# A change to a kernel

A Trainium2 kernel in Tile for eight cores. Each change is traced through the code before it is run; then its result is given, and at the end why.

## The inputs

From the reference program:

~~~python
kernel_name = 'mk_decoder_postln_d1_seqx_r2_5411ae'
~~~

The reference program's inputs, by name, type and shape, before any split over the cores:

~~~text
x: bfloat16 [8, 512, 512]
ctx_768: bfloat16 [8, 512, 384]
L0_attn_ln_gamma: bfloat16 [512]
L0_attn_ln_beta: bfloat16 [512]
L0_attn_w_qkv: bfloat16 [512, 3072]
L0_attn_w_out: bfloat16 [1024, 512]
L0_attn_log_temp: bfloat16 [1]
L0_xattn_Wq: bfloat16 [512, 512]
L0_xattn_bq: bfloat16 [512]
L0_xattn_Wk: bfloat16 [384, 512]
L0_xattn_bk: bfloat16 [512]
L0_xattn_Wv: bfloat16 [384, 512]
L0_xattn_bv: bfloat16 [512]
L0_xattn_Wo: bfloat16 [512, 512]
L0_xattn_bo: bfloat16 [512]
L0_ffn_W_fc: bfloat16 [2048, 512]
L0_ffn_b_fc: bfloat16 [2048]
L0_ffn_A_fc: bfloat16 [16, 512]
L0_ffn_B_fc: bfloat16 [2048, 16]
L0_ffn_W_proj: bfloat16 [512, 2048]
L0_ffn_b_proj: bfloat16 [512]
L0_ffn_A_proj: bfloat16 [16, 2048]
L0_ffn_B_proj: bfloat16 [512, 16]
~~~

## The kernel

This version passes the check below.

~~~python
from concourse import mybir
import concourse.bass as bass
from concourse.masks import make_identity
from concourse.replica_groups import get_cc_xor_peer_info
F32 = mybir.dt.float32
BF = mybir.dt.bfloat16
F16 = mybir.dt.float16
I32 = mybir.dt.int32
A = mybir.AluOpType
AF = mybir.ActivationFunctionType
AX = mybir.AxisListType
RG = [list(range(8))]
NCORE = ("core_a", "core_b", "hbm")
OFF = 1536.0
POTC = float.fromhex("0x1.fffffcp+0") / 127.0
def input_shard_spec():
    return {
        "x": (NCORE, None, None),
        "ctx_768": (NCORE, None, None),
        "L0_ffn_W_fc": (NCORE, None),
        "L0_ffn_B_fc": (NCORE, None),
        "L0_ffn_W_proj": (None, NCORE),
        "L0_ffn_A_proj": (None, NCORE),
    }
def kernel(tc, ins, outs):
    nc = tc.nc
    V, S, G, PE, SP = nc.vector, nc.scalar, nc.gpsimd, nc.tensor, nc.sync
    out = outs[0]
    import contextlib
    with contextlib.ExitStack() as es:
        P = es.enter_context(tc.sbuf_pool(name="const", bufs=1))
        W = es.enter_context(tc.sbuf_pool(name="work", bufs=2))
        psA = es.enter_context(tc.psum_pool(name="psA", bufs=2))
        psB = es.enter_context(tc.psum_pool(name="psB", bufs=4))
        def pa(dt=F32, shape=(128, 2, 512)):
            return psA.tile(list(shape), dt, name="pa", tag="pa")
        def pb(dt=F32, shape=(128, 512)):
            return psB.tile(list(shape), dt, name="pb", tag="pb")
        def const(shape, dt, name):
            return P.tile(shape, dt, name=name)
        idf = const([128, 128], F32, "idf")
        make_identity(nc, idf[:])
        idb = const([128, 128], BF, "idb")
        idh = const([128, 128], F16, "idh")
        G.tensor_copy(idb[:], idf[:])
        G.tensor_copy(idh[:], idf[:])
        ones = const([128, 128], BF, "ones")
        V.memset(ones[:], 1.0)
        c129 = const([128, 1], BF, "c129")
        V.memset(c129[:], 129.0)
        eps = const([128, 1], F32, "eps")
        V.memset(eps[:], 1e-5)
        mhalf = const([128, 4], F32, "mhalf")
        V.memset(mhalf[:], -0.5)
        S.preload_act_table_set("natural_log_exp_and_others")
        xs = const([128, 4, 512], BF, "xs")
        SP.dma_start(out=xs[:], in_=ins["x"][0].rearrange("(t p) d -> p t d", p=128))
        gbr = const([8, 128], BF, "gbr")
        S.dma_start(out=gbr[0:4, :], in_=ins["L0_attn_ln_gamma"].rearrange("(k p) -> k p", p=128))
        S.dma_start(out=gbr[4:8, :], in_=ins["L0_attn_ln_beta"].rearrange("(k p) -> k p", p=128))
        lt = const([128, 1], BF, "lt")
        S.dma_start(out=lt[:], in_=ins["L0_attn_log_temp"][:].partition_broadcast(128))
        AR = es.enter_context(tc.tile_pool(name="arena", bufs=1))
        def at(kb, shape, dt, name):
            return AR.tile(shape, dt, name=name, offset=int(kb * 1024))
        wqkv = at(0, [128, 4, 3072], BF, "wqkv")
        wv_ = ins["L0_attn_w_qkv"].rearrange("(k p) n -> p k n", p=128)
        pid = SP.partition_id()
        wsl = at(116, [128, 4, 384], BF, "wsl")
        SP.dma_start(out=wsl[:], in_=wv_[:, :, bass.ds(pid * 384, 384)])
        for c in range(3):
            SP.dma_start(out=wqkv[:, :, c * 1024:(c + 1) * 1024], in_=wv_[:, :, c * 1024:(c + 1) * 1024])
        raw = [at(24 + 16 * i, [128, 8, 512], F32, f"raw{i}") for i in range(3)]
        wout = at(112, [128, 8, 512], BF, "wout")
        def sc(name, n=1):
            return const([128, n], F32, name)
        def pot(dst, src, mul=None):
            if mul is not None:
                V.tensor_scalar(dst, src, mul, 1e-8, A.mult, A.max)
                V.tensor_scalar(dst, dst, POTC, None, A.mult)
            else:
                V.tensor_scalar(dst, src, 1e-8, POTC, A.max, A.mult)
            V.tensor_scalar(dst.bitcast(I32), dst.bitcast(I32), 0x7F800000, None, A.bitwise_and)
        def warm(p, n, rhs=None):
            for _ in range(n):
                mm = PE.matmul(p, lhsT=idb[:], rhs=xs[:, 0, :] if rhs is None else rhs, start=True, stop=True)
                if rhs is None:
                    tc.keep_in_program_order(mm)
        nbar = [0]
        def xpart(src, k, name):
            dst = sc(name, k)
            p = pa(F32, (128, 8, 128)) if k > 4 else pb(F32, (128, 4, 128))
            for i in range(k):
                PE.matmul(p[:, i, :], lhsT=src[:, i:i + 1].to_broadcast([128, 128]), rhs=idf[:], start=True, stop=True)
            V.tensor_reduce(dst[:], p[:, 0:k, :], AX.X, A.max)
            return dst
        def gmax(src, k, nwarm=0):
            nbar[0] += 1
            nm = f"gm{nbar[0]}"
            mine = xpart(src, k, nm + "m")
            if nwarm:
                warm(pb()[:], nwarm)
            ev = const([128, 8, k], F32, nm + "e")
            with tc.collective(replica_groups=RG, shared_outs=[ev[:]], sems=1) as cc:
                (recv,) = cc.sems
                cc.remote_dma_broadcast_einops(ev[:], mine[:], remote_sem=recv, repeat="R p f -> S p R f")
                cc.wait_inc(recv, 16, acquire=[ev[:]])
            dst = sc(nm, k)
            V.tensor_reduce(dst[:], ev[:].rearrange("p r k -> p k r"), AX.X, A.max)
            return dst
        junk = const([128, 2048], BF, "junk")
        def absmax(dst, src, eng=None):
            V.tensor_reduce(dst, src, AX.XY if len(src.shape) == 3 else AX.X, A.max, apply_absolute_value=True)
        def posmax(dst, src):
            V.tensor_scalar(junk[:, 0:src.free_size()], src, 1.0, 0.0, A.mult, A.max, accum_out=dst)
        def ln_stats(src, tag, tiles, act=False):
            n = len(tiles)
            st = W.tile([128, n, 6], F32, name="st", tag=f"st{n}")
            mv = const([128, n, 2], F32, tag + "mv")
            rs = const([128, n], F32, tag + "rs")
            for i, t in enumerate(tiles):
                V.bn_stats(st[:, i, :], src(t))
                V.bn_aggr(mv[:, i, :], st[:, i, :])
            if act:
                S.activation(rs[:], mv[:, :, 1], AF.Ln, bias=eps[:])
                S.activation(rs[:], rs[:], AF.Exp, scale=-0.5)
            else:
                G.tensor_scalar(rs[:], mv[:, :, 1], 1e-5, None, A.add)
                G.tensor_tensor(rs[:], rs[:], mhalf[:, 0:n], A.pow)
            return rs, mv[:, :, 0]
        pg = pb(BF, (128, 8))
        PE.transpose(pg[:], gbr[:], idb[0:8, 0:8])
        gcol = const([128, 8], F32, "gcol")
        V.tensor_copy(gcol[:], pg[:])
        gm_ = sc("gm_", 2)
        V.tensor_reduce(gm_[:], gcol[:].rearrange("p (a k) -> p a k", a=2), AX.X, A.max, apply_absolute_value=True)
        gmx = xpart(gm_, 2, "gmx")
        gsc = sc("gsc", 2)
        pot(gsc[:], gmx[:])
        V.tensor_scalar(gsc[:], gsc[:], 12582912.0, None, A.mult)
        for i in range(2):
            V.tensor_scalar(gcol[:, 4 * i:4 * i + 4], gcol[:, 4 * i:4 * i + 4], gsc[:, i:i + 1], gsc[:, i:i + 1], A.add, A.subtract)
        xh = at(104, [128, 4, 512], F32, "xh")
        for t in range(4):
            rs, mu = ln_stats(lambda t: xs[:, t, :], f"ln0{t}", [t], act=True)
            last = V.tensor_scalar(xh[:, t, :], xs[:, t, :], mu, rs[:], A.subtract, A.mult)
        loc = sc("loc", 2)
        with tc.issue_after(last.ins):
            absmax(loc[:, 1:2], wsl[:])
        h = at(96, [128, 4, 512], F32, "h")
        hm = sc("hm", 4)
        for k in range(4):
            p = pb()
            for t in range(4):
                PE.transpose(p[:, t * 128:(t + 1) * 128], xh[:, t, k * 128:(k + 1) * 128], idf[:])
            S.activation(h[:, k, :], p[:], AF.Identity, bias=gcol[:, 4 + k:5 + k], scale=gcol[:, k:k + 1])
            absmax(hm[:, k:k + 1], h[:, k, :])
        V.tensor_reduce(loc[:, 0:1], hm[:], AX.X, A.max)
        g0 = gmax(loc, 2, 10)
        s_hw = sc("s_hw", 2)
        pot(s_hw[:], g0[:, 0:2])
        s_h, s_w = s_hw[:, 0:1], s_hw[:, 1:2]
        i_hw = sc("i_hw", 2)
        V.reciprocal(i_hw[:], s_hw[:])
        i_h = i_hw[:, 0:1]
        bigw = sc("bigw")
        V.tensor_scalar(bigw[:], s_w, 12582912.0, None, A.mult)
        wosl = at(119, [128, 512], BF, "wosl")
        G.tensor_copy(wosl[0:1, 0:1], s_h[0:1])
        first = SP.dma_start(out=wosl[:], in_=ins["L0_attn_w_out"][bass.ds(pid * 128, 128), :])
        with tc.issue_after(first.ins):
            wfc = const([128, 2, 512], BF, "wfc")
            SP.dma_start(out=wfc[:], in_=ins["L0_ffn_W_fc"].rearrange("(t p) i -> p t i", p=128))
            wpj = const([128, 4, 256], BF, "wpj")
            SP.dma_start(out=wpj[:], in_=ins["L0_ffn_W_proj"].rearrange("(t p) f -> p t f", p=128))
            ctx = const([128, 4, 384], BF, "ctx")
            SP.dma_start(out=ctx[:], in_=ins["ctx_768"][0].rearrange("(t p) d -> p t d", p=128))
            Wk = const([128, 3, 512], BF, "Wk")
            Wv = const([128, 3, 512], BF, "Wv")
            Wq = const([128, 4, 512], BF, "Wq")
            Wo = const([128, 4, 512], BF, "Wo")
            for t, n in ((Wk, "Wk"), (Wv, "Wv"), (Wq, "Wq"), (Wo, "Wo")):
                SP.dma_start(out=t[:], in_=ins["L0_xattn_" + n].rearrange("(k p) n -> p k n", p=128))
            afc = const([16, 512], BF, "afc")
            SP.dma_start(out=afc[:], in_=ins["L0_ffn_A_fc"][:])
            apj = const([16, 256], BF, "apj")
            SP.dma_start(out=apj[:], in_=ins["L0_ffn_A_proj"][:])
            bfc = const([128, 2, 16], BF, "bfc")
            SP.dma_start(out=bfc[:], in_=ins["L0_ffn_B_fc"].rearrange("(t p) r -> p t r", p=128))
            bpj = const([128, 4, 16], BF, "bpj")
            SP.dma_start(out=bpj[:], in_=ins["L0_ffn_B_proj"].rearrange("(t p) r -> p t r", p=128))
            def colvec(name, nt, tag):
                t = const([128, nt], BF, tag)
                with nc.allow_non_contiguous_dma(reason="small bias vectors"):
                    SP.dma_start(out=t[:], in_=ins[name].rearrange("(t p) -> p t", p=128))
                return t, const([128, nt], F32, tag + "f")
            bqb, bqf = colvec("L0_xattn_bq", 4, "bq")
            bkb, bkf = colvec("L0_xattn_bk", 4, "bk")
            bvb, _ = colvec("L0_xattn_bv", 4, "bv")
            bfcb, bfcf = colvec("L0_ffn_b_fc", 16, "bfcv")
            bob = const([128, 512], BF, "bob")
            bpb = const([128, 512], BF, "bpb")
            SP.dma_start(out=bob[:], in_=ins["L0_xattn_bo"][:].partition_broadcast(128))
            SP.dma_start(out=bpb[:], in_=ins["L0_ffn_b_proj"][:].partition_broadcast(128))
        hT = at(112, [128, 4, 512], BF, "hT")
        for k in range(4):
            t16 = W.tile([128, 512], F16, name="h16", tag="t16")
            V.tensor_scalar(t16[:], h[:, k, :], i_h, OFF - 0.5 + 2.0 ** -9, A.mult, A.add)
            V.tensor_scalar(hT[:, k, :], t16[:], OFF, None, A.subtract)
        def transpose4(src, ident, nk, post):
            for k in range(nk):
                p = pb(BF, (128, 512))
                for t in range(4):
                    PE.transpose(p[:, t * 128:(t + 1) * 128], src[:, t, k * 128:(k + 1) * 128], ident[:])
                post(k, p)
        one = sc("one")
        V.memset(one[:], 1.0)
        nbigw = sc("nbigw")
        V.tensor_scalar(nbigw[:], bigw[:], -1.0, None, A.mult)
        for c in range(6):
            for k in range(4):
                wsl_ = wqkv[:, k, c * 512:(c + 1) * 512]
                if c < 4:
                    V.tensor_scalar(wsl_, wsl_, bigw[:], nbigw[:], A.add, A.add)
                else:
                    jk = junk[:].bitcast(F32)[:, (k % 2) * 512:(k % 2) * 512 + 512]
                    G.tensor_scalar(jk, wsl_, one[:], bigw[:], A.mult, A.add)
                    G.tensor_scalar(wsl_, jk, one[:], nbigw[:], A.mult, A.add)
        rm = sc("rm", 12)
        for i in (0, 1):
            for j in range(0, 8, 2):
                p = pa()
                for u in range(2):
                    c0 = i * 1024 + (j + u) * 128
                    for k in range(4):
                        PE.matmul(p[:, u, :], lhsT=wqkv[:, k, c0:c0 + 128], rhs=hT[:, k, :], start=k == 0, stop=k == 3)
                S.activation(raw[i][:, j:j + 2, :], p[:], AF.Identity)
                absmax(rm[:, i * 4 + j // 2:i * 4 + j // 2 + 1], raw[i][:, j:j + 2, :])
        for t in range(4):
            p = pa()
            for u in range(2):
                c0 = 2048 + u * 512
                for k in range(4):
                    PE.matmul(p[:, u, :], lhsT=hT[:, k, t * 128:(t + 1) * 128], rhs=wqkv[:, k, c0:c0 + 512], start=k == 0, stop=k == 3)
            S.activation(raw[2][:, 2 * t:2 * t + 2, :], p[:], AF.Identity)
            absmax(rm[:, 8 + t:9 + t], raw[2][:, 2 * t:2 * t + 2, :])
        rml = sc("rml", 4)
        absmax(rml[:, 1:2], wosl[:])
        absmax(rml[:, 2:3], wfc[:])
        absmax(rml[:, 3:4], wpj[:])
        V.tensor_reduce(rml[:, 0:1], rm[:], AX.X, A.max)
        g1 = gmax(rml, 4)
        s_q = sc("s_q")
        pot(s_q[:], g1[:, 0:1], s_h)
        i_q = sc("i_q")
        V.reciprocal(i_q[:], s_q[:])
        c1 = sc("c1")
        V.tensor_tensor(c1[:], s_h, i_q[:], A.mult)
        QT = at(72, [128, 8, 512], BF, "QT")
        KT = at(80, [128, 8, 512], BF, "KT")
        VV = at(88, [128, 8, 512], BF, "VV")
        offt = const([128, 1], F32, "offt")
        V.memset(offt[:], OFF - 0.5 + 2.0 ** -11)
        for j in range(8):
            for i, dst in ((0, QT), (1, KT)):
                t16 = W.tile([128, 512], F16, name="t16", tag=f"q16{i}")
                e = V if j == 0 else G
                e.tensor_scalar(t16[:], raw[i][:, j, :], c1[:], offt[:], A.mult, A.add)
                e.tensor_scalar(dst[:, j, :], t16[:], 1.0, -OFF, A.mult, A.add)
        for j in range(0, 8, 2):
            t16 = W.tile([128, 2, 512], F16, name="v16", tag="v16")
            G.tensor_scalar(t16[:], raw[2][:, j:j + 2, :], c1[:], offt[:], A.mult, A.add)
            G.tensor_scalar(VV[:, j:j + 2, :], t16[:], 1.0, -OFF, A.mult, A.add)
        s_wo = sc("s_wo")
        pot(s_wo[:], g1[:, 1:2])
        i_wo = sc("i_wo")
        V.reciprocal(i_wo[:], s_wo[:])
        nbo = sc("nbo")
        V.tensor_scalar(nbo[:], s_wo[:], -OFF, None, A.mult)
        SP.dma_start(out=wout[:], in_=ins["L0_attn_w_out"].rearrange("(k p) n -> p k n", p=128))
        offr = sc("offr")
        V.memset(offr[:], OFF)
        for f, b in ((bqf, bqb), (bkf, bkb), (bfcf, bfcb)):
            G.tensor_copy(f[:], b[:])
        tmp = sc("tmp")
        S.activation(tmp[:], lt[:], AF.Exp)
        tmi = const([128, 1], I32, "tmi")
        V.tensor_scalar(tmi[:], tmp[:], 4096.0, -0.4999, A.mult, A.add)
        V.tensor_copy(tmp[:], tmi[:])
        dsc = sc("dsc")
        V.tensor_tensor(dsc[:], s_q[:], s_q[:], A.mult)
        V.tensor_scalar(dsc[:], dsc[:], tmp[:], 32.0 / 4096.0, A.mult, A.mult)
        Y = [at(16 * g, [128, 4, 4, 512], F16, f"Y{g}") for g in range(4)]
        ym = sc("ym", 16)
        for hp in range(8):
            g, hh = divmod(2 * hp, 4)
            for mt in range(4):
                pt = pa()
                for e in range(2):
                    o = e * 64
                    PE.matmul(pt[:, e, :], lhsT=KT[o:o + 64, hp, mt * 128:(mt + 1) * 128], rhs=QT[o:o + 64, hp, :], start=True, stop=True)
                S.activation(Y[g][:, hh:hh + 2, mt, :], pt[:], AF.Identity, scale=1.0 / 32.0)
            for e in range(2):
                yi = Y[g][:, hh + e, :, :].rearrange("p m n -> p (m n)").bitcast(I32)
                ab = W.tile([128, 1024], I32, name="ab", tag="ab")
                V.tensor_scalar(ab[:], yi, 0x7FFF7FFF, None, A.bitwise_and)
                posmax(ym[:, 2 * hp + e:2 * hp + e + 1], ab[:].bitcast(F16))
        ctxT = at(104, [128, 3, 512], BF, "ctxT")
        transpose4(ctx, idb, 3, lambda k, p: S.activation(ctxT[:, k, :], p[:], AF.Identity))
        KX = const([128, 4, 512], BF, "KX")
        VX = const([128, 4, 512], BF, "VX")
        for j in range(4):
            p = pb()
            for k in range(3):
                PE.matmul(p[:], lhsT=Wk[:, k, j * 128:(j + 1) * 128], rhs=ctxT[:, k, :], start=k == 0, stop=k == 2)
            S.activation(KX[:, j, :], p[:], AF.Identity, bias=bkf[:, j:j + 1])
            p = pb()
            for k in range(3):
                PE.matmul(p[:], lhsT=ctxT[:, k, j * 128:(j + 1) * 128], rhs=Wv[:, k, :], start=k == 0, stop=k == 2)
            S.activation(VX[:, j, :], p[:], AF.Identity)
        bx = const([128, 512], F32, "bx")
        p = pb()
        for k in range(4):
            PE.matmul(p[:], lhsT=bvb[:, k:k + 1].to_broadcast([128, 128]), rhs=Wo[:, k, :], start=k == 0, stop=False)
        PE.matmul(p[:], lhsT=ones[0:1, :], rhs=bob[0:1, :], start=False, stop=True)
        S.activation(bx[:], p[:], AF.Identity)
        yml = sc("yml")
        V.tensor_reduce(yml[:], ym[:], AX.X, A.max)
        g2 = gmax(yml, 1)
        s_d = sc("s_d")
        pot(s_d[:], g2[:], dsc[:])
        i_d = sc("i_d")
        V.reciprocal(i_d[:], s_d[:])
        c3 = sc("c3")
        V.tensor_tensor(c3[:], dsc[:], i_d[:], A.mult)
        eb = sc("eb")
        V.tensor_scalar(eb[:], s_d[:], -(OFF + 127.0), None, A.mult)
        pc = pb(F32, (128, 8))
        for j in range(8):
            for mt in range(4):
                PE.matmul(pc[:, j:j + 1], lhsT=VV[:, 2 * mt + j // 4, (j % 4) * 128:(j % 4) * 128 + 128], rhs=c129[:], start=mt == 0, stop=mt == 3)
        ncor = sc("ncor", 8)
        V.tensor_scalar(ncor[:], pc[:], -1.0, None, A.mult)
        am = sc("am", 16)
        EB = [y[:].bitcast(BF) for y in Y]
        sums = {}
        def expo(i):
            g, hh = divmod(i, 4)
            ps = sums[i] = pb(F32, (128, 4))
            yv = Y[g][:, hh, :, :].rearrange("p m n -> p (m n)")
            ev_ = EB[g][:, hh, :, :]
            (G if i >= 2 else V).tensor_scalar(yv, yv, c3[:], offt[:], A.mult, A.add)
            S.activation(ev_.rearrange("p m n -> p (m n)"), yv, AF.Exp, bias=eb[:], scale=s_d[:])
            for nt in range(4):
                for mt in range(4):
                    PE.matmul(ps[:, nt:nt + 1], lhsT=ev_[:, mt, nt * 128:(nt + 1) * 128], rhs=ones[:, 0:1], start=mt == 0, stop=mt == 3)
        def norm(i):
            g, hh = divmod(i, 4)
            rnb = W.tile([128, 4], BF, name="rnb", tag="rnb")
            with nc.allow_low_precision("softmax reciprocal in bf16"):
                V.reciprocal(rnb[:], sums[i][:])
            p = pb()
            for c in range(4):
                PE.matmul(p[:, c * 128:(c + 1) * 128], lhsT=rnb[:, c:c + 1].to_broadcast([128, 128]), rhs=idb[:], start=True, stop=True)
            rb = W.tile([128, 512], BF, name="rb", tag="rb")
            r = S.activation(rb[:], p[:], AF.Identity)
            ev_ = EB[g][:, hh, :, :]
            (G if i in (9, 11, 13) else V).tensor_tensor(ev_, ev_, rb[:].unsqueeze(1).to_broadcast([128, 4, 512]), A.mult)
            return r
        def amax(i):
            posmax(am[:, i:i + 1], EB[i // 4][:, i % 4, :, :].rearrange("p m n -> p (m n)"))
        for i in range(16):
            expo(i)
            if i:
                norm(i - 1)
            if i > 1:
                amax(i - 2)
        last_r = norm(15)
        amax(14)
        amax(15)
        with tc.issue_after(last_r.ins):
            for k in range(0, 8, 2):
                t16 = W.tile([128, 2, 512], F16, name="w16", tag="v16")
                S.activation(t16[:], wout[:, k:k + 2, :], AF.Identity, bias=offr[:], scale=i_wo[:])
                S.activation(wout[:, k:k + 2, :], t16[:], AF.Identity, bias=nbo[:], scale=s_wo[:])
        aml = sc("aml")
        V.tensor_reduce(aml[:], am[:], AX.X, A.max)
        g3 = gmax(aml, 1)
        s_a = sc("s_a")
        pot(s_a[:], g3[:])
        i_a = sc("i_a")
        V.reciprocal(i_a[:], s_a[:])
        aoff = sc("aoff")
        V.memset(aoff[:], 128.5 + 2.0 ** -10)
        O = at(96, [128, 8, 512], F32, "O")
        om = sc("om", 8)
        for hp in range(8):
            g, hh = divmod(2 * hp, 4)
            for e in range(2):
                ev_ = EB[g][:, hh + e, :, :].rearrange("p m n -> p (m n)")
                k = "VVPAVVPVAVPVVAPV"[2 * hp + e]
                if k == "P":
                    G.tensor_scalar(ev_, ev_, i_a[:], aoff[:], A.mult, A.add)
                elif k == "A":
                    S.activation(ev_, ev_, AF.Identity, bias=aoff[:], scale=i_a[:])
                else:
                    V.tensor_scalar(ev_, ev_, i_a[:], aoff[:], A.mult, A.add)
            p = pb()
            for mt in range(4):
                for e in range(2):
                    hd = (2 * hp + e) * 64
                    PE.matmul(p[e * 64:e * 64 + 64, :], lhsT=VV[:, 2 * mt + hd // 512, hd % 512:hd % 512 + 64], rhs=EB[g][:, hh + e, mt, :], start=mt == 0, stop=mt == 3)
            S.activation(O[:, hp, :], p[:], AF.Identity, bias=ncor[:, hp:hp + 1])
            absmax(om[:, hp:hp + 1], O[:, hp, :])
        oml = sc("oml")
        V.tensor_reduce(oml[:], om[:], AX.X, A.max)
        g4 = gmax(oml, 1, 9)
        s_aq = sc("s_aq")
        V.tensor_tensor(s_aq[:], s_a[:], s_q[:], A.mult)
        s_o = sc("s_o")
        pot(s_o[:], g4[:], s_aq[:])
        i_o = sc("i_o")
        V.reciprocal(i_o[:], s_o[:])
        c5 = sc("c5")
        V.tensor_tensor(c5[:], s_aq[:], i_o[:], A.mult)
        OB = at(64, [128, 8, 512], BF, "OB")
        for j in range(0, 8, 2):
            t16 = W.tile([128, 2, 512], F16, name="o16", tag="v16")
            if j < 4:
                V.tensor_scalar(t16[:], O[:, j:j + 2, :], c5[:], offt[:], A.mult, A.add)
                V.tensor_scalar(OB[:, j:j + 2, :], t16[:], 1.0, -OFF, A.mult, A.add)
            else:
                S.activation(t16[:], O[:, j:j + 2, :], AF.Identity, bias=offt[:], scale=c5[:])
                (V if j < 6 else G).tensor_scalar(OB[:, j:j + 2, :], t16[:], 1.0, -OFF, A.mult, A.add)
        pm = sc("pm", 4)
        pp = [pa(), pa()]
        def oproj(t, k):
            return PE.matmul(pp[t // 2][:, t % 2, :], lhsT=OB[:, k, t * 128:(t + 1) * 128], rhs=wout[:, k, :], start=k == 0, stop=k == 7)
        for k in range(8):
            for t in range(2):
                oproj(t, k)
        for t in range(2, 4):
            for k in range(8):
                last_o = oproj(t, k)
        for t in range(4):
            absmax(pm[:, t:t + 1], pp[t // 2][:, t % 2, :])
        fsc = sc("fsc", 2)
        V.tensor_scalar(fsc[:], g1[:, 2:4], 1.0 / 127.0, None, A.mult)
        fin = sc("fin", 2)
        V.reciprocal(fin[:], fsc[:])
        fin2 = sc("fin2", 2)
        V.tensor_scalar(fin2[:], fin[:], 2.0, None, A.mult)
        fnb = sc("fnb", 2)
        V.tensor_scalar(fnb[:], fsc[:], -OFF, None, A.mult)
        wfc16 = wfc[:].bitcast(F16)
        G.tensor_scalar(wfc16, wfc[:], fin[:, 0:1], offr[:], A.mult, A.add)
        wpj16 = wpj[:].bitcast(F16)
        G.tensor_scalar(wpj16, wpj[:], fin[:, 1:2], offr[:], A.mult, A.add)
        with tc.issue_after(last_o.ins):
            p = pb(BF, (128, 1024))
            for t in range(2):
                PE.transpose(p[0:16, t * 128:(t + 1) * 128], bfc[:, t, :], idb[:])
            for t in range(4):
                PE.transpose(p[0:16, 256 + t * 128:256 + (t + 1) * 128], bpj[:, t, :], idb[:])
            bfcT = const([16, 256], BF, "bfcT")
            bpjT = const([16, 512], BF, "bpjT")
            V.tensor_scalar(bfcT[:], p[0:16, 0:256], fin2[0:16, 0:1], None, A.mult)
            V.tensor_scalar(bpjT[:], p[0:16, 256:768], fin2[0:16, 1:2], None, A.mult)
            wfT = const([128, 4, 256], BF, "wfT")
            wpT = const([128, 2, 512], BF, "wpT")
            for i2 in range(2):
                p = pb(F32, (128, 2, 256))
                for i in range(2):
                    ib = i2 * 2 + i
                    PE.matmul(p[:, i, :], lhsT=afc[:, ib * 128:(ib + 1) * 128], rhs=bfcT[:], start=i == 0, stop=False, skip_group_check=True)
                    for t in range(2):
                        PE.matmul(p[:, i, t * 128:(t + 1) * 128], lhsT=wfc16[:, t, ib * 128:(ib + 1) * 128], rhs=idh[:], start=False, stop=True, skip_group_check=True)
                S.activation(wfT[:, i2 * 2:i2 * 2 + 2, :], p[:], AF.Identity, bias=fnb[:, 0:1], scale=fsc[:, 0:1])
            for fb in range(2):
                p = pb()
                PE.matmul(p[:], lhsT=apj[:, fb * 128:(fb + 1) * 128], rhs=bpjT[:], start=True, stop=False, skip_group_check=True)
                for t in range(4):
                    PE.matmul(p[:, t * 128:(t + 1) * 128], lhsT=wpj16[:, t, fb * 128:(fb + 1) * 128], rhs=idh[:], start=False, stop=True, skip_group_check=True)
                S.activation(wpT[:, fb, :], p[:], AF.Identity, bias=fnb[:, 1:2], scale=fsc[:, 1:2])
        pml = sc("pml")
        V.tensor_reduce(pml[:], pm[:], AX.X, A.max)
        g5 = gmax(pml, 1)
        s_y = sc("s_y")
        pot(s_y[:], g5[:], s_o[:])
        i_y = sc("i_y")
        V.reciprocal(i_y[:], s_y[:])
        c6 = sc("c6")
        V.tensor_tensor(c6[:], s_o[:], i_y[:], A.mult)
        res = const([128, 4, 512], F32, "res")
        x1 = at(96, [128, 4, 512], BF, "x1")
        x1T = at(100, [128, 4, 512], BF, "x1T")
        QX = at(104, [128, 4, 512], BF, "QX")
        OX = at(108, [128, 4, 512], BF, "OX")
        x2 = at(112, [128, 4, 512], BF, "x2")
        x2T = at(116, [128, 4, 512], BF, "x2T")
        WFT = at(32, [128, 8, 1024], BF, "WFT")
        WPT = at(48, [128, 8, 1024], BF, "WPT")
        for dst, src in ((WFT, wfT), (WPT, wpT)):
            with tc.collective(replica_groups=RG, shared_outs=[dst[:]], sems=1) as cc:
                (recv,) = cc.sems
                cc.remote_dma_broadcast_einops(dst[:], src[:].rearrange("p a b -> p (a b)"), remote_sem=recv, repeat="R p f -> S p R f")
                cc.wait_inc(recv, 16, acquire=[dst[:]])
        blocks = [(0, 2), (2, 2)]
        HT = [at(72 + 8 * b, [128, 16, 256], BF, f"HT{b}") for b in range(2)]
        def norm_T(src, bT, t0, n, tag, add):
            for t in range(t0, t0 + n):
                rs, mu = ln_stats(lambda t: res[:, t, :], f"{tag}{t}", [t], act=src is x1)
                V.tensor_scalar(src[:, t, :], res[:, t, :], mu, rs[:], A.subtract, A.mult)
                p = pb(BF, (128, 4, 128))
                for k in range(4):
                    PE.transpose(p[:, k, :], src[:, t, k * 128:(k + 1) * 128], idb[:])
                if src is x1 and t0 == 0:
                    S.activation(bT[:, :, t * 128:(t + 1) * 128], p[:], AF.Identity)
                else:
                    V.tensor_copy(bT[:, :, t * 128:(t + 1) * 128], p[:])
                nb = W.tile([128, 1], F32, name="nb", tag="nb")
                G.tensor_scalar(nb[:], mu, -1.0, rs[:], A.mult, A.mult)
                G.tensor_scalar(res[:, t, :], res[:, t, :], rs[:], nb[:], A.mult, A.add)
                G.tensor_tensor(res[:, t, :], res[:, t, :], add, A.add)
        r16 = junk[:].bitcast(F16).rearrange("p (t d) -> p t d", t=4)
        for t in range(4):
            S.activation(r16[:, t, :], pp[t // 2][:, t % 2, :], AF.Identity, bias=offt[:], scale=c6[:])
        warm(pb()[:], 10, r16[:, 0, :].bitcast(BF))
        for b, (t0, n) in enumerate(blocks):
            c0, cn = t0 * 128, n * 128
            for t in range(t0, t0 + n):
                V.scalar_tensor_tensor(res[:, t, :], r16[:, t, :], s_y[:], xs[:, t, :], A.mult, A.add)
            norm_T(x1, x1T, t0, n, f"ln1{b}", bx[:])
            for j in range(4):
                p = pb()
                for k in range(4):
                    PE.matmul(p[:, 0:cn], lhsT=Wq[:, k, j * 128:(j + 1) * 128], rhs=x1T[:, k, c0:c0 + cn], start=k == 0, stop=k == 3)
                if b == 0 and j % 2:
                    S.activation(QX[:, j, c0:c0 + cn], p[:, 0:cn], AF.Identity, bias=bqf[:, j:j + 1])
                else:
                    V.tensor_scalar(QX[:, j, c0:c0 + cn], p[:, 0:cn], bqf[:, j:j + 1], None, A.add)
        last_exp = None
        EX = {}
        def xexp(b, g):
            nonlocal last_exp
            t0, n = blocks[b]
            c0, cn = t0 * 128, n * 128
            E = EX[b, g] = at(8 * g, [128, 4, 4, cn], BF, f"E{b}{g}")
            for hh in range(0, 4, 2):
                for m2 in range(2):
                    pt = pa(F32, (128, 2, 2, 256))
                    if b == 0:
                        warm(pt[:, 0, :, :].rearrange("p a b -> p (a b)"), 1, r16[:, 0, :].bitcast(BF))
                    for u in range(2):
                        mt = m2 * 2 + u
                        for e in range(2):
                            o = (hh + e) * 32
                            PE.matmul(pt[:, e, u, 0:cn], lhsT=KX[o:o + 32, g, mt * 128:(mt + 1) * 128], rhs=QX[o:o + 32, g, c0:c0 + cn], start=True, stop=True, tile_position=(o, 0))
                    last_exp = S.activation(E[:, hh:hh + 2, 2 * m2:2 * m2 + 2, :].rearrange("p a b c -> p a (b c)"), pt[:, :, :, 0:cn].rearrange("p a b c -> p a (b c)"), AF.Exp, scale=32.0 ** -0.5)
        def xav(b, g):
            t0, n = blocks[b]
            c0, cn = t0 * 128, n * 128
            E = EX[b, g]
            p = pb(F32, (128, 2, 256))
            for w in (1, 0):
                for mt in range(4):
                    for hh in range(4):
                        o = hh * 32
                        lhs = ones[:, 0:32] if w else VX[:, mt, g * 128 + o:g * 128 + o + 32]
                        PE.matmul(p[o:o + 32, w, 0:cn], lhsT=lhs, rhs=E[:, hh, mt, :], start=mt == 0, stop=mt == 3, tile_position=(0, o))
            rx = W.tile([128, 256], F32, name="rx", tag="rb")
            V.reciprocal(rx[:, 0:cn], p[:, 1, 0:cn])
            V.tensor_tensor(OX[:, g, c0:c0 + cn], p[:, 0, 0:cn], rx[:, 0:cn], A.mult)
        every = [at(8 * t, [128, 8, 512], BF, f"every{t}") for t in range(4)]
        ov = out.rearrange("b (t p) d -> t p b d", p=128)
        y = at(96, [128, 4, 512], BF, "y")
        def to_rank0(cc, t):
            recv = cc.sems[t]
            for arm in tc.SwitchCoreId([mybir.EngineType.Pool], n=128):
                r = arm.logical % 8
                to = get_cc_xor_peer_info(arm.logical, r)
                cc.remote_dma(every[t][:, r, :], y[:, t, :], remote_sem=recv, pid=to.peer_pid, routing_id=to.peer_routing_id, dma_engine_mask=to.peer_dma_mask)
                if r == 0:
                    incs = [bin(get_cc_xor_peer_info(arm.logical ^ q, q).peer_dma_mask).count("1") for q in range(8)]
                    cc.wait_inc(recv, sum(incs), acquire=[every[t][:]])
        def pre(b):
            t0, n = blocks[b]
            for t in range(t0, t0 + n):
                p = pb()
                for k in range(4):
                    PE.matmul(p[:], lhsT=OX[:, k, t * 128:(t + 1) * 128], rhs=Wo[:, k, :], start=k == 0, stop=k == 3)
                V.tensor_tensor(res[:, t, :], res[:, t, :], p[:], A.add)
        def pren(b):
            t0, n = blocks[b]
            norm_T(x2, x2T, t0, n, f"ln2{b}", bpb[:])
        def fc(b, f0, f1):
            t0, n = blocks[b]
            c0, cn = t0 * 128, n * 128
            for f in range(f0, f1):
                p = pb()
                for k in range(4):
                    w0 = k * 256 + (f % 2) * 128
                    PE.matmul(p[:, 0:cn], lhsT=WFT[:, f // 2, w0:w0 + 128], rhs=x2T[:, k, c0:c0 + cn], start=k == 0, stop=k == 3)
                if b == 0:
                    V.tensor_scalar(HT[b][:, f, :], p[:, 0:cn], bfcf[:, f:f + 1], None, A.add)
                else:
                    S.activation(HT[b][:, f, :], p[:, 0:cn], AF.Gelu, bias=bfcf[:, f:f + 1])
        def proj(t):
            b, i = divmod(t, 2)
            p = pb()
            for f in range(16):
                PE.matmul(p[:], lhsT=HT[b][:, f, i * 128:(i + 1) * 128], rhs=WPT[:, f // 2, (f % 2) * 512:(f % 2) * 512 + 512], start=f == 0, stop=f == 15)
            return p
        def fin(t, p):
            V.tensor_tensor(res[:, t, :], res[:, t, :], p[:], A.add)
            rs, mu = ln_stats(lambda t: res[:, t, :], f"ln3{t}", [t])
            V.tensor_scalar(y[:, t, :], res[:, t, :], mu, rs[:], A.subtract, A.mult)
        for g in range(4):
            xexp(0, g)
            if g:
                xav(0, g - 1)
        xexp(1, 0)
        xav(0, 3)
        xexp(1, 1)
        pre(0)
        pren(0)
        xav(1, 0)
        fc(0, 0, 4)
        xexp(1, 2)
        xav(1, 1)
        fc(0, 4, 10)
        xexp(1, 3)
        xav(1, 2)
        fc(0, 10, 16)
        xav(1, 3)
        with tc.issue_after(last_exp.ins):
            for f in range(0, 16, 4):
                S.activation(HT[0][:, f:f + 4, :], HT[0][:, f:f + 4, :], AF.Gelu)
            pre(1)
            p0 = proj(0)
            pren(1)
            fin(0, p0)
            fin(1, proj(1))
            fc(1, 0, 16)
        with tc.collective(replica_groups=RG, shared_outs=[e[:] for e in every], sems=4) as cc:
            for t in range(4):
                if t > 1:
                    fin(t, proj(t))
                to_rank0(cc, t)
                SP.dma_start(out=ov[t], in_=every[t][:], cond=pid == 0)
~~~

## The check

Each version is built for the chip and then run in the instruction-level simulator with its race detector on. The run must end, and the outputs must be finite and agree with the reference within bounds. A version can fail by a data race, a semaphore race, a deadlock, NaN or inf, wrong values, a read of memory that it has not written, or a refusal by the build. The simulator fills memory that was never written with NaN and refuses most reads of bytes that still belong to an earlier tile. Tile gives a tile its slot at its first write; tiles of one tag take their slots in the order in which the code first writes them, while other ready work may be reordered; a deadlock over slots is found when the kernel is built.

## Change 1, to the kernel above

~~~diff
--- before.py
+++ after.py
@@ -87,11 +87,12 @@
                 if rhs is None:
                     tc.keep_in_program_order(mm)
         nbar = [0]
+        last_x = [None]
         def xpart(src, k, name):
             dst = sc(name, k)
             p = pa(F32, (128, 8, 128)) if k > 4 else pb(F32, (128, 4, 128))
             for i in range(k):
-                PE.matmul(p[:, i, :], lhsT=src[:, i:i + 1].to_broadcast([128, 128]), rhs=idf[:], start=True, stop=True)
+                last_x[0] = PE.matmul(p[:, i, :], lhsT=src[:, i:i + 1].to_broadcast([128, 128]), rhs=idf[:], start=True, stop=True)
             V.tensor_reduce(dst[:], p[:, 0:k, :], AX.X, A.max)
             return dst
         def gmax(src, k, nwarm=0):
@@ -250,6 +251,16 @@
         absmax(rml[:, 3:4], wpj[:])
         V.tensor_reduce(rml[:, 0:1], rm[:], AX.X, A.max)
         g1 = gmax(rml, 4)
+        ctxT = at(104, [128, 3, 512], BF, "ctxT")
+        KX = const([128, 4, 512], BF, "KX")
+        VX = const([128, 4, 512], BF, "VX")
+        with tc.issue_after(last_x[0].ins):
+            transpose4(ctx, idb, 3, lambda k, p: S.activation(ctxT[:, k, :], p[:], AF.Identity))
+            for j in range(4):
+                p = pb()
+                for k in range(3):
+                    PE.matmul(p[:], lhsT=Wk[:, k, j * 128:(j + 1) * 128], rhs=ctxT[:, k, :], start=k == 0, stop=k == 2)
+                S.activation(KX[:, j, :], p[:], AF.Identity, bias=bkf[:, j:j + 1])
         s_q = sc("s_q")
         pot(s_q[:], g1[:, 0:1], s_h)
         i_q = sc("i_q")
@@ -280,6 +291,10 @@
         SP.dma_start(out=wout[:], in_=ins["L0_attn_w_out"].rearrange("(k p) n -> p k n", p=128))
         offr = sc("offr")
         V.memset(offr[:], OFF)
+        for k in range(0, 8, 2):
+            t16 = W.tile([128, 2, 512], F16, name="w16", tag="v16")
+            G.tensor_scalar(t16[:], wout[:, k:k + 2, :], i_wo[:], offr[:], A.mult, A.add)
+            G.tensor_scalar(wout[:, k:k + 2, :], t16[:], s_wo[:], nbo[:], A.mult, A.add)
         for f, b in ((bqf, bqb), (bkf, bkb), (bfcf, bfcb)):
             G.tensor_copy(f[:], b[:])
         tmp = sc("tmp")
@@ -305,28 +320,21 @@
                 ab = W.tile([128, 1024], I32, name="ab", tag="ab")
                 V.tensor_scalar(ab[:], yi, 0x7FFF7FFF, None, A.bitwise_and)
                 posmax(ym[:, 2 * hp + e:2 * hp + e + 1], ab[:].bitcast(F16))
-        ctxT = at(104, [128, 3, 512], BF, "ctxT")
-        transpose4(ctx, idb, 3, lambda k, p: S.activation(ctxT[:, k, :], p[:], AF.Identity))
-        KX = const([128, 4, 512], BF, "KX")
-        VX = const([128, 4, 512], BF, "VX")
-        for j in range(4):
-            p = pb()
-            for k in range(3):
-                PE.matmul(p[:], lhsT=Wk[:, k, j * 128:(j + 1) * 128], rhs=ctxT[:, k, :], start=k == 0, stop=k == 2)
-            S.activation(KX[:, j, :], p[:], AF.Identity, bias=bkf[:, j:j + 1])
-            p = pb()
-            for k in range(3):
-                PE.matmul(p[:], lhsT=ctxT[:, k, j * 128:(j + 1) * 128], rhs=Wv[:, k, :], start=k == 0, stop=k == 2)
-            S.activation(VX[:, j, :], p[:], AF.Identity)
-        bx = const([128, 512], F32, "bx")
-        p = pb()
-        for k in range(4):
-            PE.matmul(p[:], lhsT=bvb[:, k:k + 1].to_broadcast([128, 128]), rhs=Wo[:, k, :], start=k == 0, stop=False)
-        PE.matmul(p[:], lhsT=ones[0:1, :], rhs=bob[0:1, :], start=False, stop=True)
-        S.activation(bx[:], p[:], AF.Identity)
         yml = sc("yml")
         V.tensor_reduce(yml[:], ym[:], AX.X, A.max)
         g2 = gmax(yml, 1)
+        bx = const([128, 512], F32, "bx")
+        with tc.issue_after(last_x[0].ins):
+            for j in range(4):
+                p = pb()
+                for k in range(3):
+                    PE.matmul(p[:], lhsT=ctxT[:, k, j * 128:(j + 1) * 128], rhs=Wv[:, k, :], start=k == 0, stop=k == 2)
+                V.tensor_copy(VX[:, j, :], p[:])
+            p = pb()
+            for k in range(4):
+                PE.matmul(p[:], lhsT=bvb[:, k:k + 1].to_broadcast([128, 128]), rhs=Wo[:, k, :], start=k == 0, stop=False)
+            PE.matmul(p[:], lhsT=ones[0:1, :], rhs=bob[0:1, :], start=False, stop=True)
+            V.tensor_copy(bx[:], p[:])
         s_d = sc("s_d")
         pot(s_d[:], g2[:], dsc[:])
         i_d = sc("i_d")
@@ -365,7 +373,7 @@
             rb = W.tile([128, 512], BF, name="rb", tag="rb")
             r = S.activation(rb[:], p[:], AF.Identity)
             ev_ = EB[g][:, hh, :, :]
-            (G if i in (9, 11, 13) else V).tensor_tensor(ev_, ev_, rb[:].unsqueeze(1).to_broadcast([128, 4, 512]), A.mult)
+            (G if i in (9, 11) else V).tensor_tensor(ev_, ev_, rb[:].unsqueeze(1).to_broadcast([128, 4, 512]), A.mult)
             return r
         def amax(i):
             posmax(am[:, i:i + 1], EB[i // 4][:, i % 4, :, :].rearrange("p m n -> p (m n)"))
@@ -373,16 +381,14 @@
             expo(i)
             if i:
                 norm(i - 1)
-            if i > 1:
+            if i > 1 and i - 2 not in (9, 11):
                 amax(i - 2)
-        last_r = norm(15)
+            if i == 14:
+                amax(9)
+        norm(15)
         amax(14)
+        amax(11)
         amax(15)
-        with tc.issue_after(last_r.ins):
-            for k in range(0, 8, 2):
-                t16 = W.tile([128, 2, 512], F16, name="w16", tag="v16")
-                S.activation(t16[:], wout[:, k:k + 2, :], AF.Identity, bias=offr[:], scale=i_wo[:])
-                S.activation(wout[:, k:k + 2, :], t16[:], AF.Identity, bias=nbo[:], scale=s_wo[:])
         aml = sc("aml")
         V.tensor_reduce(aml[:], am[:], AX.X, A.max)
         g3 = gmax(aml, 1)
~~~

### Trace

1. The diff, hunk by hunk.
 - Hunk 1: `last_x = [None]`, and `xpart` stores each matmul in `last_x[0]`. No memory is touched.
 - Hunk 2, after `g1 = gmax(rml, 4)`: `ctxT` (arena 104 KB), `KX` and `VX` are declared here. Under `issue_after(last_x[0].ins)` come the ctx transposes, the `ctxT` copies, and the K matmuls with `S.activation(KX..., bias=bkf[:, j:j + 1])`. `pb` slots are used.
 - Hunk 3, after `V.memset(offr[:], OFF)`: four pairs of G `tensor_scalar` on `wout`, tag `v16`.
 - Hunk 4: the old ctx/KX/VX/bx block goes. VX and bx move after `g2`, evacuated by V.
 - Hunk 5: norm 13 moves from G to V.
 - Hunk 6: the `amax` order changes for 9 and 11. The ScalarE quantisation of `wout` and `last_r` go.

2. Hunk 1. Could `last_x[0]` be `None` where it is used? `gmax(rml, 4)` calls `xpart(src, 4, ...)`, whose loop runs i = 0..3 and stores the last matmul. At `g2`, k = 1 and the stored matmul is i = 0. Both uses follow a `gmax`, so the value is an instruction. The edge goes only to instructions on that engine (PE), and each points back to an earlier matmul, so no cycle starts here.

3. Hunk 2, arena place. `ctxT` is 3*512*2 = 3072 bytes, 104 to 107 KB. Earlier tenants are `xh` (104 to 112) and nothing else: `raw2` spans 56 to 72, `h` 96 to 104, `hT` 112 to 116, `wsl` 116 to 119. Is `xh` finished? Its last readers are the PE transposes into `h`, which precede `g0`. The later tenant `O` at 96 to 112 is first written after `g3`, and the VX matmuls, the last readers of `ctxT`, are coded before that. The place closes.

4. Hunk 2, operands of the transposes and matmuls. `ctx` and `Wk` are loaded by `SP.dma_start` in the block after `first`, earlier in the code. `idb` is written at the top. `transpose4` is defined before the qkv section, so the name exists. `KX[:, j, :]` is 512 bf16 from a PSUM tile of 512 F32, one bank; legal for ScalarE.

5. Hunk 2, the bias. Who writes `bkf` before `S.activation(KX[:, j, :], p[:], AF.Identity, bias=bkf[:, j:j + 1])`?
 `colvec` does `SP.dma_start(out=t[:], ...)` into `t`, which is `bkb`, and returns `const([128, nt], F32, tag + "f")` as the second value, with no write to it. So after `bkb, bkf = colvec("L0_xattn_bk", 4, "bk")` only `bkb` holds data.
 The only writer of `bkf` in the code is
 `for f, b in ((bqf, bqb), (bkf, bkb), (bfcf, bfcb)): G.tensor_copy(f[:], b[:])`.
 In the new code that loop stands after `pot(s_q...)`, the QT/KT/VV quantisation, the `wout` load, `V.memset(offr[:], OFF)` and the new `wout` loop. The KX block stands directly after `g1 = gmax(rml, 4)`, ahead of all of these.

6. Could scheduling put the copy first? The dependencies follow the traced order. When the activation is traced for j = 0, `bkf[:, 0:1]` has no earlier write, so there is no write for it to wait on. When the copy is traced, it comes after a read and must wait for the read. The order is thus fixed as read, then write, for all four of j = 0, 1, 2, 3. In the old code the KX block stood after the scores loop, far beyond the copy, so the move is what inverts the pair.

7. What the read meets. `bkf` is a tile of `const` (bufs=1) with its own name, so no earlier tile gives it data. A tile gets its slot at its first write, and here the first access is a read. The bytes are either never written (NaN in the simulator) or not yet owned by this tile. Whether the builder notices the read without a write before simulation cannot be seen in the printed lines. By content it is a read of memory never written. If it went unnoticed, NaN would enter KX, the cross-attention scores and the output.

8. Hunk 3. `wout` is loaded just before by DMA; `i_wo`, `s_wo`, `nbo` are written before the load, and `offr` before the loop. Each G operand is in SBUF, which is legal, since GpSimd is barred only from PSUM. Arithmetic: wout*i_wo + 1536 rounded into F16 (spacing 1 from 1024 to 2048), then times s_wo plus -1536*s_wo; the same values as the ScalarE pair computed. Tag `v16` has 2 slots, shared with the VV tiles before it, which are read at once by the following G line, and with `o16` later. Each tile's last reader stands directly after its writer, so no slot cycle arises. Consecutive Pool instructions are dependent here; each core reads its own partitions, since both instructions map partition to itself.

9. Hunk 4. `ctxT`, `Wv`, `bvb`, `Wo`, `bob` are all written earlier. `V.tensor_copy(VX[:, j, :], p[:])` reads one PSUM tensor and writes bf16 in SBUF; legal. `bx` gets the full accumulation: 4 matmuls with start on k = 0, then the ones-row matmul with stop. VX and bx are read only after `g5`. Closed.

10. Hunks 5 and 6. `amax` coverage: the trips i = 2..15 give 0..13 without 9 and 11; i = 14 adds 9; the tail adds 14, 11 and 15. All 16 columns of `am` are written once. `amax(9)` at i = 14 follows `norm(9)` at i = 10; `amax(11)` follows `norm(11)` at i = 12; `amax(13)` at i = 15 follows `norm(13)` at i = 14. `last_r` has no remaining user. `wout` is quantised before the first `oproj`. Closed.

11. Weighing. One fault was found and it holds on every schedule: the KX activation reads `bkf` before the only line that writes it. The other hunks close. The forecast is a failure by reading memory not yet written; a report as NaN or as a build refusal is the less likely form.

Verdict before the run: it reads memory that it has not written, or goes out of bounds (chance of passing: 3 in 100).

### Result

The version read memory that it had not written, or went out of bounds.

~~~text
concourse.bass_interp.WorkerFailure: Worker process crashed during simulation: 1 (exit code 1), 2 (exit code 1), 3 (exit code 1), 4 (exit code 1), 5 (exit code 1), 6 (exit code 1), 7 (exit code 1), 8 (exit code 1)
Worker 1 raised RuntimeError: Attempt to read data for sbuf tensor bkf_291 (id: 64) accessed memory that's uninitialized
(The other workers' errors are in this exception's `raised`, and on stderr.)
~~~

## Trying a fix

Step 5 found this fault: worker 1 names `bkf_291`, the tile `bkf` that the KX activations take as bias ahead of the `G.tensor_copy` loop. A repair must write `bkf` first; moving the whole loop ahead of the ctx block does so and keeps the early KX work.

~~~diff
--- before.py
+++ after.py
@@ -252,4 +252,6 @@
         V.tensor_reduce(rml[:, 0:1], rm[:], AX.X, A.max)
         g1 = gmax(rml, 4)
+        for f, b in ((bqf, bqb), (bkf, bkb), (bfcf, bfcb)):
+            G.tensor_copy(f[:], b[:])
         ctxT = at(104, [128, 3, 512], BF, "ctxT")
         KX = const([128, 4, 512], BF, "KX")
@@ -296,6 +298,4 @@
             G.tensor_scalar(t16[:], wout[:, k:k + 2, :], i_wo[:], offr[:], A.mult, A.add)
             G.tensor_scalar(wout[:, k:k + 2, :], t16[:], s_wo[:], nbo[:], A.mult, A.add)
-        for f, b in ((bqf, bqb), (bkf, bkb), (bfcf, bfcb)):
-            G.tensor_copy(f[:], b[:])
         tmp = sc("tmp")
         S.activation(tmp[:], lt[:], AF.Exp)
~~~

The copies now precede every reader of the three float tiles, and their bf16 sources are loaded before `g1`, so each bias read waits for a write. No tile or byte is added. What remains is a fault that the crash hid, such as one in the GpSimd rounding of `wout`. That looks closed in the code, so a pass is likely. Chance of passing: 90 in 100.

The patched version passed the check.

The run confirms that writing `bkf` ahead of the KX activations removes the refused read; the patched version was not run on a chip. The patch cures the fault and keeps every part of the change. In the code the three small copies now stand before the QT, KT and VV work. The other hunks passed only together, so none is proven alone, and the printed code shows no other float bias read before its copy.

## Why change 1 failed

The rule that decides the case comes from the stated check, which refuses a read of bytes that were never written, and from Tile taking dependencies in traced order: a later writer can only be held behind the read. Before the change the KX block stood after the scores loop, and so after the copy. The fault is real on a chip too (not run): by the code, `KX` would be biased with whatever those bytes held in place of `L0_xattn_bk`. A small finite value there shifts all of one query's scores alike and cancels in the softmax but for rounding; NaN, or a value large enough to overflow the `AF.Exp`, which subtracts no maximum, would spoil the output.

The trace in hindsight. The forecast was right. Step 5 decided it, by finding the sole writer of `bkf` below its moved reader, and step 6 showed that the order cannot invert.

The result settles step 7's doubt: the build let the read through and the simulator refused it as uninitialized. Step 7 left builder behaviour open instead of guessing.

The patched version passed with the other hunks in place, which agrees with steps 3, 4 and 8 to 10, where those were traced as sound.

To carry over. When a block is moved earlier in a Tile kernel, trace every operand, small bias columns included, to the line that writes that very tile, and check that the line still precedes the read; a helper that returns a tile may not have filled it.
